# A change to a kernel

A Trainium2 kernel in Tile. Each change is traced through the code before it is run; then its result is given, and at the end why.

## The inputs

From the reference program:

~~~python
kernel_name = 'mk_cond_resid_d2_seqx_r2_c85c95'
~~~

The reference program's inputs, by name, type and shape:

~~~text
x: float32 [8, 512, 512]
cond_1024: float32 [8, 512]
L0_cond_base_layer: float32 [512, 512]
L0_cond_w1: float32 [512, 512]
L0_cond_b1: float32 [512]
L0_cond_w2: float32 [512, 8192]
L0_cond_b2: float32 [8192]
L0_cond_ln_g: float32 [512]
L0_cond_ln_b: float32 [512]
L1_cond_router_W: float32 [1024, 8]
L1_cond_router_bias: float32 [8]
L1_cond_w1: float32 [512, 1024]
L1_cond_w3: float32 [512, 1024]
L1_cond_w2: float32 [1024, 512]
L1_cond_W1e: float32 [8, 512, 512]
L1_cond_W2e: float32 [8, 512, 512]
~~~

## The kernel

This version passes the check below.

~~~python
from contextlib import ExitStack
import concourse.bass as bass
import concourse.tile as tile
from concourse import mybir
from concourse.masks import make_identity
from concourse._compat import with_exitstack
F32 = mybir.dt.float32
F16 = mybir.dt.float16
I32 = mybir.dt.int32
U32 = mybir.dt.uint32
AF = mybir.ActivationFunctionType
ALU = mybir.AluOpType
AX = mybir.AxisListType
P = 128
D = 512
NB = 8
NT = 32
NE = 8
HS = 1024
RANK = 8
NSLOT = 71
PRE = (0, 5, 3, 4, 1)
POST = (2, 6, 7)
LN_EPS = 1e-5
SX = 16.0
SBASE = 16.0
SXA = 64.0
SH = 64.0
SW = 1024.0
SZ = 4.0
SG = 0.25
PASSES = ((0, 0), (0, 1), (1, 0))
@with_exitstack
def cond_resid_kernel(
    ctx: ExitStack,
    tc: tile.TileContext,
    x: bass.AP,
    cond: bass.AP,
    base_layer: bass.AP,
    c_w1: bass.AP,
    c_b1: bass.AP,
    c_w2: bass.AP,
    c_b2: bass.AP,
    ln_g: bass.AP,
    ln_b: bass.AP,
    router_W: bass.AP,
    router_bias: bass.AP,
    s_w1: bass.AP,
    s_w3: bass.AP,
    s_w2: bass.AP,
    W1e: bass.AP,
    W2e: bass.AP,
    out: bass.AP,
):
    nc = tc.nc
    PSUM = bass.MemoryType.PSUM
    xf = x.flatten_outer_dims()
    cst = ctx.enter_context(tc.tile_pool(name="cst", bufs=1, side="left"))
    big = ctx.enter_context(tc.tile_pool(name="big", bufs=1, side="left"))
    dram = ctx.enter_context(tc.tile_pool(name="dram", bufs=1, space=bass.MemoryType.DRAM))
    ps = ctx.enter_context(tc.tile_pool(name="ps", bufs=1, space=PSUM))
    x2d = dram.tile([NT * P, 2 * D], F16, name="x2d")
    bd = dram.tile([NB * 4 * P, D], F32, name="bd")
    yd = dram.tile([NSLOT * P, D], F32, name="yd")
    def bank(tag, bufs, name, shape=(P, 512), dtype=F32):
        return ps.tile(list(shape), dtype, tag=tag, bufs=bufs, name=name)
    def split(hi, lo, src, scale):
        nc.scalar.activation(hi, src, AF.Copy, scale=scale)
        nc.vector.scalar_tensor_tensor(lo, src, scale, hi, op0=ALU.mult, op1=ALU.subtract)
    identF = cst.tile([P, P], F32, name="identF")
    make_identity(nc, identF)
    identH = cst.tile([P, P], F16, name="identH")
    nc.vector.tensor_copy(identH, identF)
    iotaF = cst.tile([P, P], F32, name="iotaF")
    iotaH = cst.tile([P, P], F16, name="iotaH")
    tokF = cst.tile([P, NT], F32, name="tokF")
    ones = cst.tile([P, P], F16, name="ones")
    nc.vector.memset(ones, 1.0)
    tri = cst.tile([P, P], F16, name="tri")
    nc.gpsimd.affine_select(
        out=tri, in_=ones, compare_op=ALU.is_gt, fill=0.0, base=0, pattern=[[1, P]], channel_multiplier=-1
    )
    bias8 = cst.tile([P, NE], F32, name="bias8")
    s_all = cst.tile([P, NT, NE], F32, name="s_all")
    idf = cst.tile([P, NT, 2], F32, name="idf")
    r16 = cst.tile([P, 4, 16], F16, name="r16")
    tb = cst.tile([P, NB, NE], F32, name="tb")
    sl = cst.tile([P, 2, NT], U32, name="sl")
    gate = cst.tile([P, 2, NT], F32, name="gate")
    ids = cst.tile([P, NSLOT], U32, name="ids")
    eidx = cst.tile([1, NSLOT], I32, name="eidx")
    xt = big.tile([P, NB, 4, 2, 4, P], F16, name="xt")
    ws1 = big.tile([P, 2, 4, HS], F16, name="ws1")
    ws3 = big.tile([P, 2, 4, HS], F16, name="ws3")
    ws2 = big.tile([P, 2, 8, D], F16, name="ws2")
    wk = ctx.enter_context(tc.tile_pool(name="wk", bufs=1, side="left", reuse_waits="tile"))
    w2e = xt.rearrange("p e t h c m -> p e (t h c m)").rearrange("p e (h c o) -> p e h c o", h=2, c=4)
    w2st = ws1.rearrange("p a c n -> p (a c n)").bitcast(F32).rearrange("p (n w) -> p n w", n=4)
    w2hl = ws3.rearrange("p a c n -> p (a c n)").rearrange("p (n h w) -> p n h w", n=4, h=2)
    ws2v = ws2.rearrange("p a f o -> p (a f o)")
    xbp = ws2v[:, 0 : NB * 4 * 96].rearrange("p (b c m) -> p b c m", b=NB, c=4)
    y0a = ws2v[:, 4096:8192].bitcast(F32).rearrange("p (t o) -> p t o", t=4)
    def transposed(dst, src):
        nc.sync.dma_start_transpose(dst, src)
    def stile(tag, bufs, name, shape=(P, D), dtype=F32):
        return wk.tile(list(shape), dtype, tag=tag, bufs=bufs, name=name)
    def shared_blocks(blocks):
        prev = None
        def second(lo, hi):
            b, f, a, py, _ = prev
            for t in range(lo, hi):
                for i, (ha, hw) in enumerate(PASSES):
                    nc.tensor.matmul(
                        py[t],
                        a[:, ha, t * P : (t + 1) * P],
                        ws2[:, hw, f, :],
                        start=(f == 0 and i == 0),
                        stop=(f == 7 and i == 2),
                    )
        def finished():
            b, f, _, py, finish = prev
            if f == 7:
                for t in range(4):
                    finish(b, t, py[t])
        py = None
        for b, xsrc, finish in blocks:
            for f in range(8):
                pp = []
                for i, w in enumerate((ws1, ws3)):
                    pp.append(bank(("p1", "p3")[i], 1, f"pp{b}_{f}_{i}"))
                    n = 0
                    for c in range(4):
                        for hw, hx in PASSES:
                            nc.tensor.matmul(
                                pp[i],
                                w[:, hw, c, f * P : (f + 1) * P],
                                xsrc[:, :, hx, c, :],
                                start=(n == 0),
                                stop=(n == 11),
                            )
                            n += 1
                    yield b, f, i
                s = stile("s", 2, f"s{b}_{f}")
                nc.scalar.activation(s, pp[0], AF.Silu, scale=1.0 / SW)
                mark["dve"] = nc.vector.tensor_tensor(s, pp[1], s, op=ALU.mult)
                a = stile("aT", 2, f"a{b}_{f}", (P, 2, D), F16)
                split(a[:, 0, :], a[:, 1, :], s, SG / SW)
                if prev is not None:
                    second(0, 2)
                    yield b, f, 2
                    second(2, 4)
                    finished()
                    yield b, f, 3
                if f == 0:
                    py = [bank("py", 4, f"py{b}_{t}") for t in range(4)]
                prev = (b, f, a, py, finish)
        yield None
        second(0, 4)
        finished()
    mark = {}
    KS = 1.0 / (SG * SW * 3.0)
    def finish_pre(b, t, py):
        r0 = b * 512 + t * P
        xh = stile("fx", 2, f"fxh{b}_{t}", (P, 2, D), F16)
        nc.sync.dma_start(xh.rearrange("p h c -> p (h c)"), x2d[r0 : r0 + P, :])
        acc = stile("fx", 2, f"facc{b}_{t}")
        nc.vector.scalar_tensor_tensor(acc, py, KS, xh[:, 0, :], op0=ALU.mult, op1=ALU.add)
        nc.vector.tensor_tensor(acc, acc, xh[:, 1, :], op=ALU.add)
        nc.sync.dma_start(bd[r0 : r0 + P, :], acc)
    with ExitStack() as c12:
        p12 = c12.enter_context(tc.tile_pool(name="p12", bufs=1, side="right", reuse_waits="tile"))
        y0r = p12.tile([P, 2, 4, D], F32, name="y0r")
        def y0_of(b, t):
            if b == 0:
                return y0a[:, t, :]
            if b < 3:
                return y0r[:, b - 1, t, :]
            v = xt[:, b + 3].rearrange("p t h c m -> p (t h c m)").bitcast(F32)
            return v[:, t * D : (t + 1) * D]
        iotaI = p12.tile([P, P], I32, tag="sz", bufs=4, name="iotaI")
        nc.gpsimd.iota(iotaI, pattern=[[1, P]], base=0, channel_multiplier=0)
        nc.vector.tensor_copy(iotaF, iotaI)
        nc.vector.tensor_copy(iotaH, iotaI)
        tokI = p12.tile([P, NT], I32, tag="sz", bufs=4, name="tokI")
        nc.gpsimd.iota(tokI, pattern=[[P, NT]], base=-2048, channel_multiplier=1)
        nc.vector.tensor_copy(tokF, tokI)
        cond_sb = p12.tile([NB, D], F32, tag="x2", bufs=2, name="cond_sb")
        nc.sync.dma_start(cond_sb, cond)
        gb = p12.tile([NB, 2, D], F32, tag="stg", bufs=3, name="gb")
        nc.sync.dma_start(gb[:, 0, :], ln_g[None, :].to_broadcast([NB, D]))
        nc.sync.dma_start(gb[:, 1, :], ln_b[None, :].to_broadcast([NB, D]))
        b1sb = p12.tile([P, 4], F32, name="b1sb")
        rwsb = p12.tile([P, 8, NE], F32, name="rwsb")
        b2sb = p12.tile([P, 2, 4, RANK], F32, name="b2sb")
        bw = p12.tile([P, 2, 4, D], F16, name="bw")
        def base_weights(h):
            st = w2st[:, h, :].rearrange("p (c o) -> p c o", c=2)
            nc.sync.dma_start(
                st, base_layer[h * 256 : (h + 1) * 256, :].rearrange("(c p) o -> p c o", p=P)
            )
            for i in range(2):
                c = 2 * h + i
                d = st[:, i, c * P : (c + 1) * P]
                nc.vector.scalar_tensor_tensor(d, identF, 2.0, d, op0=ALU.mult, op1=ALU.add)
                split(bw[:, 0, c, :], bw[:, 1, c, :], st[:, i, :], SBASE)
        def x_load(b, h):
            xs = p12.tile([P, 2, D], F32, tag="stg", bufs=3, name=f"xs{b}_{h}")
            r0 = b * 512 + h * 256
            nc.sync.dma_start(xs, xf[r0 : r0 + 256, :].rearrange("(t p) c -> p t c", p=P))
            return xs
        def x_turn(b, h, xs):
            for i in range(2):
                t = 2 * h + i
                pt = bank(("tr", "rs")[t % 2], 1, f"xp{b}_{t}", (P, 4, P))
                for c in range(4):
                    nc.tensor.transpose(pt[:, c, :], xs[:, i, c * P : (c + 1) * P], identF)
                split(xt[:, b, t, 0], xt[:, b, t, 1], pt, SX)
        def x_block(b):
            for h in range(2):
                x_turn(b, h, x_load(b, h))
        def base_mm(po, b, t, stop):
            n = 0
            for c in range(4):
                for hx, hb in PASSES:
                    nc.tensor.matmul(
                        po,
                        xt[:, b, t, hx, c, :],
                        bw[:, hb, c, :],
                        start=(n == 0),
                        stop=(stop and n == 11),
                    )
                    n += 1
        def base_block(b):
            for t in range(4):
                po = bank(("p1", "p3")[t % 2], 1, f"pb{b}_{t}")
                base_mm(po, b, t, True)
                nc.scalar.activation(y0_of(b, t), po, AF.Copy, scale=1.0 / (SX * SBASE))
        xs0 = x_load(0, 0)
        base_weights(0)
        xs1 = x_load(0, 1)
        base_weights(1)
        with nc.allow_non_contiguous_dma(reason="small vectors"):
            nc.sync.dma_start(b1sb, c_b1.rearrange("(c p) -> p c", p=P))
        x_turn(0, 0, xs0)
        x_turn(0, 1, xs1)
        stats = p12.tile([NB, 6], F32, name="stats")
        nc.vector.bn_stats(stats, cond_sb)
        mv = p12.tile([NB, 2], F32, name="mv")
        nc.vector.bn_aggr(mv, stats)
        ve = p12.tile([NB, 1], F32, name="ve")
        nc.vector.tensor_scalar_add(ve, mv[:, 1:2], LN_EPS)
        rec = p12.tile([NB, 1], F32, name="rec")
        nc.vector.reciprocal(rec, ve)
        rs0 = p12.tile([NB, 1], F32, name="rs0")
        nc.scalar.activation(rs0, rec, AF.Sqrt)
        tn = p12.tile([NB, 1], F32, name="tn")
        nc.vector.tensor_mul(tn, rs0, rs0)
        nc.vector.tensor_mul(tn, tn, ve)
        nc.vector.tensor_scalar(tn, tn, -0.5, 1.5, op0=ALU.mult, op1=ALU.add)
        rs = p12.tile([NB, 1], F32, name="rs")
        nc.vector.tensor_mul(rs, rs0, tn)
        ae = p12.tile([NB, D], F32, tag="x2", bufs=2, name="ae")
        nc.vector.tensor_scalar(ae, cond_sb, mv[:, 0:1], rs, op0=ALU.subtract, op1=ALU.mult)
        nc.vector.tensor_mul(ae, ae, gb[:, 0, :])
        nc.vector.tensor_add(ae, ae, gb[:, 1, :])
        cT = p12.tile([P, 2, 4, NB], F32, name="cT")
        pct = bank("py", 4, "pct", (P, 2, 4, NB))
        for i, src in enumerate((ae, cond_sb)):
            for c in range(4):
                nc.tensor.transpose(pct[:, i, c, :], src[:, c * P : (c + 1) * P], identF[:NB, :NB])
        nc.vector.tensor_copy(cT, pct)
        pht = bank("py", 4, "pht", (P, 4, NB))
        for h in range(2):
            st = p12.tile([P, 4, 256], F32, tag="stg", bufs=3, name=f"w1st{h}")
            nc.sync.dma_start(
                st, c_w1[:, h * 256 : (h + 1) * 256].rearrange("(c p) j -> p c j", p=P)
            )
            for i in range(2):
                for c in range(4):
                    nc.tensor.matmul(
                        pht[:, 2 * h + i, :],
                        st[:, c, i * P : (i + 1) * P],
                        cT[:, 0, c, :],
                        start=(c == 0),
                        stop=(c == 3),
                    )
        hF = p12.tile([P, 4, NB], F32, name="hF")
        for j in range(4):
            nc.scalar.activation(hF[:, j, :], pht[:, j, :], AF.Gelu, bias=b1sb[:, j : j + 1])
        h16 = p12.tile([P, 4, 16], F16, name="h16")
        split(h16[:, :, 0:8], h16[:, :, 8:16], hF, SH)
        with nc.allow_non_contiguous_dma(reason="small vectors"):
            nc.sync.dma_start(rwsb, router_W.rearrange("(c p) e -> p c e", p=P))
            nc.sync.dma_start(b2sb, c_b2.rearrange("(a c p r) -> p a c r", a=2, p=P, r=RANK))
        nc.sync.dma_start(bias8, router_bias[None, :].to_broadcast([P, NE]))
        split(r16[:, :, 0:8], r16[:, :, 8:16], rwsb[:, 0:4, :], SW)
        ptl = bank("py", 4, "ptl", (NB, NE))
        for c in range(4):
            nc.tensor.matmul(
                ptl, cT[:, 1, c, :], rwsb[:, 4 + c, :], start=(c == 0), stop=(c == 3)
            )
        tl = p12.tile([NB, NE], F32, name="tl")
        nc.vector.tensor_copy(tl, ptl)
        tld = p12.tile([NB, NB, NE], F32, name="tld")
        nc.vector.tensor_tensor(
            tld,
            tl[:, None, :].to_broadcast([NB, NB, NE]),
            identF[:NB, :NB, None].to_broadcast([NB, NB, NE]),
            op=ALU.mult,
        )
        ones8 = p12.tile([NB, P], F32, name="ones8")
        nc.vector.memset(ones8, 1.0)
        ptb = bank("py", 4, "ptb", (P, NB, NE))
        nc.tensor.matmul(ptb, ones8, tld, start=True, stop=True)
        nc.vector.tensor_copy(tb, ptb)
        pxw = [bank("py", 4, f"pxw{a}", (P, 4, RANK, 16)) for a in range(2)]
        xab = [p12.tile([P, 4 * RANK, NB], F32, tag="sz", bufs=4, name=f"xab{a}") for a in range(2)]
        xap = p12.tile([P, NB, 4, 96], F16, name="xap")
        nc.gpsimd.memset(xap.rearrange("p b c m -> p (b c m)").bitcast(F32), 0.0)
        nc.gpsimd.memset(xbp.rearrange("p b c m -> p (b c m)").bitcast(F32), 0.0)
        xbt = p12.tile([96, NB, D], F16, name="xbt")
        def w2_piece(n):
            a, ch, kc = n // 16, (n // 4) % 4, n % 4
            st, wh = w2st[:, n % 4, :], w2hl[:, n % 4]
            c0 = a * 4096 + ch * 1024
            nc.sync.dma_start(st, c_w2[kc * P : (kc + 1) * P, c0 : c0 + 1024])
            split(wh[:, 0, :], wh[:, 1, :], st, SW)
            for r in range(RANK):
                for hw in range(2):
                    nc.tensor.matmul(
                        pxw[a][:, ch, r, :],
                        wh[:, hw, :].rearrange("p (d r) -> p r d", r=RANK)[:, r, :],
                        h16[:, kc, :],
                        start=(ch == 0 and kc == 0 and r == 0 and hw == 0),
                        stop=(ch == 3 and kc == 3 and r == RANK - 1 and hw == 1),
                        skip_group_check=True,
                    )
        def w2_end(a):
            xr = p12.tile([P, 4 * RANK, NB], F32, tag="x2", bufs=2, name=f"xr{a}")
            nc.vector.tensor_reduce(
                xr, pxw[a].rearrange("p c r (h b) -> p (c r) b h", h=2), AX.X, ALU.add
            )
            nc.vector.scalar_tensor_tensor(
                xab[a],
                xr,
                1.0 / (SH * SW),
                b2sb[:, a].rearrange("p c r -> p (c r)")[:, :, None].to_broadcast([P, 4 * RANK, NB]),
                op0=ALU.mult,
                op1=ALU.add,
            )
            v = xab[a].rearrange("p (c r) b -> p b c r", c=4)
            dst = (xap, xbp)[a]
            hi = dst[:, :, :, 0:8]
            nc.scalar.activation(hi, v, AF.Copy, scale=SXA)
            lo = dst[:, :, :, 8:16] if a == 0 else dst[:, :, :, 64:72]
            for c in range(4):
                nc.vector.scalar_tensor_tensor(
                    lo[:, :, c], v[:, :, c], SXA, hi[:, :, c], op0=ALU.mult, op1=ALU.subtract
                )
            if a == 0:
                for g in (32, 64):
                    nc.vector.tensor_copy(dst[:, :, :, g : g + 16], dst[:, :, :, 0:16])
            else:
                for g in (8, 32, 40):
                    nc.vector.tensor_copy(dst[:, :, :, g : g + 8], hi)
                nc.vector.tensor_copy(dst[:, :, :, 72:80], lo)
                for b in range(NB):
                    pt = bank(("tr", "rs")[b % 2], 1, f"xbtp{b}", (96, 4, P), F16)
                    for c in range(4):
                        nc.tensor.transpose(pt[:, c, :], xbp[:, b, c, :], identH)
                    nc.vector.tensor_copy(xbt[:, b, :], pt.rearrange("p c o -> p (c o)"))
        for b in range(5):
            x_block(b + 1)
            for n in range(8 * b - 1 if b else 0, 8 * b + 7):
                if n < 32:
                    w2_piece(n)
                    if n == 15:
                        w2_end(0)
                    if n == 31:
                        w2_end(1)
            base_block(b)
        szs = {}
        def lowrank_z(b, tag):
            pz = bank(tag, 4 if tag == "py" else 1, f"pz{b}", (96, 512))
            n = 0
            for c in range(4):
                for hx in range(2):
                    nc.tensor.matmul(pz, xap[:, b, c, :], xt[:, b, :, hx, c, :], start=(n == 0), stop=(n == 7))
                    n += 1
            szs[b] = sz = p12.tile([96, 512], F16, tag="sz", bufs=4, name=f"sz{b}")
            k = SZ / (SX * SXA)
            nc.scalar.activation(sz, pz, AF.Copy, scale=k)
            nc.vector.scalar_tensor_tensor(
                sz[32:64, :], pz[32:64, :], k, sz[32:64, :], op0=ALU.mult, op1=ALU.subtract
            )
        def x2_tile(b, t, fused, tag="tr", po=None):
            if po is None:
                po = bank(tag, 1, f"pl{b}_{t}")
                if fused:
                    base_mm(po, b, t, False)
            nc.tensor.matmul(po, szs[b][:, t * P : (t + 1) * P], xbt[:, b, :], start=not fused, stop=True)
            xh = p12.tile([P, 2, D], F16, tag="x2h", bufs=3, name=f"x2h{b}_{t}")
            if fused:
                split(xh[:, 0, :], xh[:, 1, :], po, 1.0 / (SX * SBASE))
            else:
                x2 = p12.tile([P, D], F32, tag="x2", bufs=2, name=f"x2_{b}_{t}")
                nc.vector.scalar_tensor_tensor(
                    x2, po, 1.0 / (SZ * SXA), y0_of(b, t), op0=ALU.mult, op1=ALU.add
                )
                split(xh[:, 0, :], xh[:, 1, :], x2, 1.0)
            r0 = b * 512 + t * P
            xh = xh.rearrange("p h c -> p (h c)")
            transposed(xt[:, b, t].rearrange("p h c m -> p (h c) m"), xh)
            nc.sync.dma_start(x2d[r0 : r0 + P, :], xh)
        def scores(b, t):
            for c in range(4):
                for hx in range(2):
                    nc.tensor.matmul(
                        prt[:, b, t, :],
                        xt[:, b, t, hx, c, :],
                        r16[:, c, :],
                        start=(c == 0 and hx == 0),
                        stop=(c == 3 and hx == 1),
                    )
            if t == 3:
                lg = s_all[:, 4 * b : 4 * b + 4, :]
                nc.vector.tensor_reduce(
                    lg, prt[:, b].rearrange("p t (h e) -> p t e h", h=2), AX.X, ALU.add
                )
                nc.vector.scalar_tensor_tensor(
                    lg,
                    lg,
                    1.0 / SW,
                    tb[:, b : b + 1, :].to_broadcast([P, 4, NE]),
                    op0=ALU.mult,
                    op1=ALU.add,
                )
        def x_late(b, t):
            xs = p12.tile([P, D], F32, tag="stg", bufs=3, name=f"xs{b}_{t}")
            r0 = b * 512 + t * P
            nc.sync.dma_start(xs, xf[r0 : r0 + P, :])
            xh = p12.tile([P, 2, D], F16, tag="x2h", bufs=3, name=f"xh{b}_{t}")
            split(xh[:, 0, :], xh[:, 1, :], xs, SX)
            transposed(
                xt[:, b, t].rearrange("p h c m -> p (h c) m"), xh.rearrange("p h c -> p (h c)")
            )
        def load_shared(n):
            st = p12.tile([P, 1024], F32, tag="stg", bufs=3, name=f"wst{n}")
            if n < 8:
                w, dst, c = (s_w1, ws1, n) if n < 4 else (s_w3, ws3, n - 4)
                nc.sync.dma_start(st, w[c * P : (c + 1) * P, :])
                split(dst[:, 0, c, :], dst[:, 1, c, :], st, SW)
            else:
                f = 2 * (n - 8)
                sv = st.rearrange("p (f o) -> p f o", f=2)
                nc.sync.dma_start(
                    sv, s_w2[f * P : (f + 2) * P, :].rearrange("(f p) o -> p f o", p=P)
                )
                split(ws2[:, 0, f : f + 2, :], ws2[:, 1, f : f + 2, :], sv, SW)
        for n in range(8):
            load_shared(n)
        ctx.enter_context(tc.manual_schedule(engines={mybir.EngineType.PE}))
        pls = [bank("py", 4, f"pl5_{t}") for t in range(2)]
        lowrank_z(0, "tr")
        for t in range(2):
            base_mm(pls[t], 5, t, False)
        lowrank_z(5, "rs")
        for t in range(4):
            x2_tile(0, t, False, ("tr", "rs", "p1", "p3")[t])
        for n in range(8, 12):
            load_shared(n)
        pls += [bank("py", 4, f"pl5_{t}") for t in range(2, 4)]
        for t in range(2, 4):
            base_mm(pls[t], 5, t, False)
        for t in range(4):
            x2_tile(5, t, True, po=pls[t])
        prt = bank("rs", 1, "prt", (P, NB, 4, 16))
        for t in range(4):
            scores(0, t)
        steps = []
        for b, fused in ((3, False), (4, False), (1, False), (2, False), (6, True), (7, True)):
            steps.append((lowrank_z, b, "tr"))
            steps += [(x2_tile, b, t, fused) for t in range(4)]
        late = [(x_late, b, t) for b in (6, 7) for t in range(4)]
        waiting = [(5, t) for t in range(4)]
        flow = shared_blocks([(b, xt[:, b], finish_pre) for b in PRE])
        fresh = []
        while steps or waiting:
            b, f, place = next(flow)
            if place == 0:
                for w in waiting:
                    scores(*w)
                waiting, fresh = fresh, []
            if steps:
                step, *args = steps.pop(0)
                step(*args)
                if step is x2_tile:
                    fresh.append(args[:2])
            if len(steps) <= 20 and late:
                step, *args = late.pop(0)
                step(*args)
            if not steps and not waiting:
                waiting, fresh = fresh, []
    p3 = ctx.enter_context(tc.tile_pool(name="p3", bufs=1, side="right", reuse_waits="tile"))
    w1t = p3.tile([P, NE, 2, 4, D], F16, name="w1t")
    w1v = w1t.rearrange("p e h c o -> p e (h c o)")
    def wtile(tag, bufs, name, shape=(P, D), dtype=F32):
        return p3.tile(list(shape), dtype, tag=tag, bufs=bufs, name=name)
    def dispatch():
        spare = w1v[:, 6:8].rearrange("p e n -> p (e n)")
        A, B = (
            spare[:, n : n + 1024].bitcast(F32).rearrange("p (a n) -> p a n", a=2)
            for n in (5120, 6144)
        )
        C = spare[:, 7168:8192].rearrange("p (a n) -> p a n", a=4)
        cn, sc = A[:, 0, :], A[:, 1, :]
        slm, tmp = B[:, 0, :], B[:, 1, :]
        nc.scalar.activation(s_all, s_all, AF.Sigmoid)
        sel = A[:, 0, :].rearrange("p (t e) -> p t e", e=NE)
        nc.vector.tensor_tensor(
            sel, s_all, bias8[:, None, :].to_broadcast([P, NT, NE]), op=ALU.add
        )
        mx = A[:, 1, :].rearrange("p (t e) -> p t e", e=NE)
        ix = B[:, 0, :].rearrange("p (t e) -> p t e", e=NE).bitcast(U32)
        for t in range(NT):
            nc.vector.max(mx[:, t, :], sel[:, t, :])
            nc.vector.max_index(ix[:, t, :], mx[:, t, :], sel[:, t, :])
        nc.vector.tensor_copy(idf, ix[:, :, 0:2])
        te = lambda a: a.rearrange("p (t e) -> p t e", e=NE)
        et = lambda a: a.rearrange("p (e t) -> p e t", t=NT)
        for k in range(2):
            nc.vector.tensor_tensor(
                te(C[:, k, :]),
                iotaF[:, None, 0:NE].to_broadcast([P, NT, NE]),
                idf[:, :, k : k + 1].to_broadcast([P, NT, NE]),
                op=ALU.is_equal,
            )
        nc.vector.tensor_add(C[:, 2, :], C[:, 0, :], C[:, 1, :])
        yield
        pd = bank("tr", 1, "pd", (P, 2, 256))
        nc.tensor.matmul(pd[:, 0, :], tri, C[:, 2, :], start=True, stop=True)
        nc.tensor.matmul(pd[:, 1, :], ones, C[:, 2, :], start=True, stop=True)
        nc.vector.tensor_copy(et(cn), te(pd[:, 1, :]).rearrange("p t e -> p e t"))
        nc.vector.tensor_tensor_scan(sc, cn, cn, 0.0, op0=ALU.add, op1=ALU.max)
        d8 = cst.tile([P, 6, NE], F32, name="d8")
        send, ne, nt, tinc, adj = (d8[:, i, :] for i in range(5))
        nc.vector.tensor_copy(send, et(sc)[:, :, NT - 1])
        nc.vector.tensor_copy(ne[:, 0:1], send[:, 0:1])
        nc.vector.tensor_tensor(ne[:, 1:], send[:, 1:], send[:, : NE - 1], op=ALU.subtract)
        n8 = cst.tile([P, NE], I32, name="n8")
        nc.vector.tensor_scalar_add(n8, ne, 127.0)
        nc.vector.tensor_single_scalar(n8, n8, 7, op=ALU.logical_shift_right)
        nc.vector.tensor_copy(nt, n8)
        nc.vector.tensor_tensor_scan(tinc, nt, nt, 0.0, op0=ALU.add, op1=ALU.max)
        nc.vector.tensor_tensor(adj, tinc, nt, op=ALU.subtract)
        nc.vector.scalar_tensor_tensor(adj, adj, 128.0, ne, op0=ALU.mult, op1=ALU.add)
        nc.vector.tensor_tensor(adj, adj, send, op=ALU.subtract)
        nc.vector.tensor_tensor(sc, sc, cn, op=ALU.subtract)
        nc.vector.tensor_tensor(
            et(sc), et(sc), adj[:, :, None].to_broadcast([P, NE, NT]), op=ALU.add
        )
        nc.vector.tensor_tensor(
            te(slm), te(pd[:, 0, :]), et(sc).rearrange("p e t -> p t e"), op=ALU.add
        )
        E = wtile("xg", 2, "dE", (P, 8, 2, NT))
        slf, sk = E[:, 0], E[:, 1]
        qrf, den = E[:, 2:4], E[:, 4:6].rearrange("p a b t -> p (a b) t")
        qr = E[:, 6:8].bitcast(U32)
        for k in range(2):
            nc.vector.tensor_tensor(tmp, slm, C[:, k, :], op=ALU.mult)
            nc.vector.tensor_reduce(slf[:, k, :], te(tmp), AX.X, ALU.add)
        nc.vector.tensor_copy(sl, slf)
        nc.vector.tensor_single_scalar(qr[:, 0], sl, 7, op=ALU.logical_shift_right)
        nc.vector.tensor_single_scalar(qr[:, 1], sl, 127, op=ALU.bitwise_and)
        nc.vector.tensor_copy(qrf, qr)
        cmp = (
            B[0:1].rearrange("p a b -> p (a b)").bitcast(F16)[:, : NSLOT * NE]
        ).rearrange("p (j e) -> p j e", e=NE)
        nc.vector.tensor_tensor(
            cmp,
            iotaF[0:1, 0:NSLOT, None].to_broadcast([1, NSLOT, NE]),
            tinc[0:1, None, :].to_broadcast([1, NSLOT, NE]),
            op=ALU.is_ge,
        )
        ef = C[0:1, 3, :].bitcast(F32)[:, :NSLOT]
        nc.vector.tensor_reduce(ef, cmp, AX.X, ALU.add)
        nc.vector.tensor_scalar_min(eidx, ef, float(NE - 1))
        rt = w1v[:, 4:6].rearrange("p e (n m) -> p (e n) m", m=P)
        qt = spare[:, : 2 * NT * NSLOT]
        qt = qt.rearrange("p (n j) -> p n j", j=NSLOT)
        H = NT // 2
        for k in range(2):
            for i in range(2):
                n0, ts = k * NT + i * H, slice(i * H, (i + 1) * H)
                nc.vector.tensor_tensor(
                    rt[:, n0 : n0 + H],
                    iotaH[:, None, :].to_broadcast([P, H, P]),
                    qrf[:, 1, k, ts, None].to_broadcast([P, H, P]),
                    op=ALU.is_equal,
                )
                q = qt[:, n0 : n0 + H]
                nc.vector.tensor_tensor(
                    q,
                    iotaH[:, None, :NSLOT].to_broadcast([P, H, NSLOT]),
                    qrf[:, 0, k, ts, None].to_broadcast([P, H, NSLOT]),
                    op=ALU.is_equal,
                )
                nc.vector.tensor_tensor(
                    q, q, tokF[:, ts, None].to_broadcast([P, H, NSLOT]), op=ALU.mult
                )
        for k in range(2):
            nc.vector.tensor_tensor(
                tmp, s_all.rearrange("p t e -> p (t e)"), C[:, k, :], op=ALU.mult
            )
            nc.vector.tensor_reduce(sk[:, k, :], te(tmp), AX.X, ALU.add)
        nc.vector.tensor_add(den[:, 0], sk[:, 0], sk[:, 1])
        nc.vector.tensor_scalar_add(den[:, 1], den[:, 0], 1e-9)
        nc.vector.reciprocal(den[:, 2], den[:, 1])
        nc.vector.tensor_single_scalar(den[:, 1], den[:, 0], 1e-9, op=ALU.is_gt)
        nc.vector.tensor_scalar(den[:, 3], den[:, 1], -0.5, 0.5, op0=ALU.mult, op1=ALU.add)
        nc.vector.tensor_mul(den[:, 2], den[:, 2], den[:, 1])
        for k in range(2):
            nc.vector.tensor_mul(gate[:, k, :], sk[:, k, :], den[:, 2])
            nc.vector.tensor_add(gate[:, k, :], gate[:, k, :], den[:, 3])
        nc.vector.tensor_scalar_mul(gate, gate, 1.0 / 3.0)
        yield
        pa = bank("tr", 1, "pa", (P, NSLOT))
        for n in range(2 * NT):
            nc.tensor.matmul(pa, rt[:, n], qt[:, n], start=(n == 0), stop=(n == 2 * NT - 1))
        nc.vector.tensor_scalar_add(ids, pa, 2048.0)
    def load_expert(src, dst, e, c):
        st = wtile("hT", 3, f"est{e}_{c}")
        nc.sync.dma_start(st, src[e, c * P : (c + 1) * P, :])
        split(dst[:, e, 0, c, :], dst[:, e, 1, c, :], st, SW)
    def ex_gather(j, xT):
        xg = wtile("xg", 2, f"xg{j}", (P, 2 * D), F16)
        nc.gpsimd.indirect_dma_start(
            out=xg,
            out_offset=None,
            in_=x2d,
            in_offset=bass.IndirectOffsetOnAxis(ap=ids[:, j : j + 1], axis=0),
        )
        transposed(xT.rearrange("p h c m -> p (h c) m"), xg)
        return xT
    sort = dispatch()
    next(sort)
    loads = [(W1e, w1t, e, c) for e in range(4) for c in range(4)]
    loads += [(W2e, w2e, e, c) for e in POST for c in range(4)]
    tail = [(W1e, w1t, e, c) for e in range(4, NE) for c in range(4)]
    xts = {}
    count = 0
    while True:
        at = next(flow)
        if at is None:
            break
        b, f, place = at
        count += 1
        if count == 8:
            next(sort)
        if count == 44:
            next(sort, None)
            loads += tail
        if f == 1 and place == 0 and b != PRE[0]:
            done = PRE[PRE.index(b) - 1]
            loads += [(W2e, w2e, done, c) for c in range(4)]
            if b == PRE[-1]:
                xts[0] = ex_gather(0, wtile("hT", 3, "xgt0", (P, 2, 4, P), F16))
        if place in (1, 3) and loads:
            load_expert(*loads.pop(0))
    while loads:
        load_expert(*loads.pop(0))
    def ex_mm(po, lhs, w, ev):
        n = 0
        for c in range(4):
            for hx, hw in PASSES:
                nc.tensor.matmul(
                    po,
                    lhs[:, hx, c, :],
                    w[:, bass.ds(ev, 1), hw, c, :].rearrange("p a o -> p (a o)"),
                    start=(n == 0),
                    stop=(n == 11),
                )
                n += 1
    LAG = 2
    hts, evs = {}, {}
    for j in range(NSLOT + LAG):
        if j + 1 < NSLOT:
            xT = stile("aT", 2, f"xgt{j + 1}", (P, 2, 4, P), F16)
            xts[j + 1] = ex_gather(j + 1, xT)
        if j < NSLOT:
            evs[j] = nc.tensor.value_load(eidx[0:1, j : j + 1], min_val=0, max_val=NE - 1)
            ph = bank(("p1", "p3")[j % 2], 1, f"ph{j}")
            ex_mm(ph, xts.pop(j), w1t, evs[j])
            g = stile("s", 2, f"g{j}")
            nc.scalar.activation(g, ph, AF.Gelu, scale=1.0 / SW)
            hh = stile("fx", 2, f"hh{j}", (P, 2, D), F16)
            split(hh[:, 0, :], hh[:, 1, :], g, 1.0)
            hts[j] = wtile("hT", 3, f"ht{j}", (P, 2, 4, P), F16)
            transposed(
                hts[j].rearrange("p h c m -> p (h c) m"), hh.rearrange("p h c -> p (h c)")
            )
        if j == 0:
            for _ in flow:
                pass
            for c in range(4):
                load_expert(W2e, w2e, PRE[-1], c)
        if j >= LAG:
            i = j - LAG
            po = bank("py", 4, f"pe{i}")
            ex_mm(po, hts.pop(i), w2e, evs.pop(i))
            y = stile("s", 2, f"y{i}")
            nc.scalar.activation(y, po, AF.Copy, scale=1.0 / SW)
            nc.sync.dma_start(yd[i * P : (i + 1) * P, :], y)
    np_ = len(POST)
    rows = w1v[:, np_:].rearrange("p e n -> p (e n)").bitcast(F32).rearrange(
        "p (n o) -> p n o", o=D
    )
    nrow = [0]
    def row():
        nrow[0] += 1
        return rows[:, 8 + (nrow[0] - 1) % (4 * (NE - np_) - 8), :]
    def fetch(n):
        ys = []
        if n // 4 in POST:
            acc = rows[:, POST.index(n // 4) % 2 * 4 + n % 4, :]
            xh = row().bitcast(F16)
            nc.sync.dma_start(xh, x2d[n * P : (n + 1) * P, :])
            nc.gpsimd.tensor_tensor(acc, xh[:, 0:D], xh[:, D : 2 * D], op=ALU.add)
        else:
            acc = row()
            nc.sync.dma_start(acc, bd[n * P : (n + 1) * P, :])
        for k in range(2):
            y = row()
            nc.gpsimd.indirect_dma_start(
                out=y,
                out_offset=None,
                in_=yd,
                in_offset=bass.IndirectOffsetOnAxis(ap=sl[:, k, n : n + 1], axis=0),
            )
            ys.append(y)
        return n, acc, ys
    def add_experts(n, acc, ys):
        with tc.issue_after(mark["dve"].ins):
            for k in range(2):
                nc.vector.scalar_tensor_tensor(
                    acc, ys[k], gate[:, k, n : n + 1], acc, op0=ALU.mult, op1=ALU.add
                )
    def result(n, acc):
        nc.sync.dma_start(out[n * P : (n + 1) * P, :], acc)
    accs = {}
    def finish_post(b, t, py):
        n = b * 4 + t
        acc = accs.pop(n)
        nc.vector.scalar_tensor_tensor(acc, py, KS, acc, op0=ALU.mult, op1=ALU.add)
        result(n, acc)
    for i, b in enumerate(POST):
        for t in range(4):
            r0 = b * 512 + t * P
            transposed(
                w1v[:, i, t * 1024 : (t + 1) * 1024].rearrange("p (i m) -> p i m", m=P),
                x2d[r0 : r0 + P, :],
            )
    pre = [4 * b + t for b in PRE for t in range(4)]
    queue = pre[:6] + [4 * POST[0] + t for t in range(4)] + pre[6:13]
    queue += [4 * POST[1] + t for t in range(4)] + pre[13:]
    queue += [4 * POST[2] + t for t in range(4)]
    turned = [w1v[:, i].rearrange("p (t h c m) -> p t h c m", t=4, h=2, c=4) for i in range(3)]
    fetched = []
    places = 0
    for at in shared_blocks([(b, turned[i], finish_post) for i, b in enumerate(POST)]):
        if at is None:
            continue
        places += 1
        if places % 2 == 0 and queue:
            fetched.append(fetch(queue.pop(0)))
        if places % 2 == 1 and (len(fetched) > 3 or fetched and not queue):
            n, acc, ys = fetched.pop(0)
            add_experts(n, acc, ys)
            if n // 4 in POST:
                accs[n] = acc
            else:
                result(n, acc)
    assert not queue and not fetched
_INS = [
    "x",
    "cond_1024",
    "L0_cond_base_layer",
    "L0_cond_w1",
    "L0_cond_b1",
    "L0_cond_w2",
    "L0_cond_b2",
    "L0_cond_ln_g",
    "L0_cond_ln_b",
    "L1_cond_router_W",
    "L1_cond_router_bias",
    "L1_cond_w1",
    "L1_cond_w3",
    "L1_cond_w2",
    "L1_cond_W1e",
    "L1_cond_W2e",
]
_OUTS = [((NT * P, D), "float32")]
def kernel(**inputs):
    import numpy as _np
    import concourse.bacc as _bacc
    import concourse.tile as _tile
    from concourse import mybir as _mybir
    from concourse.bass_utils import run_bass_kernel_spmd as _run
    nc = _bacc.Bacc("TRN2", target_bir_lowering=False, num_devices=1)
    arrays, args = {}, []
    for name in _INS:
        a = _np.ascontiguousarray(inputs[name])
        arrays[f"in_{name}_dram"] = a
        args.append(
            nc.dram_tensor(
                f"in_{name}_dram", a.shape, _mybir.dt.from_np(a.dtype), kind="ExternalInput"
            ).ap()
        )
    for i, (shape, dtype) in enumerate(_OUTS):
        dt = _mybir.dt.from_np(_np.dtype(dtype))
        args.append(nc.dram_tensor(f"out_{i}_dram", shape, dt, kind="ExternalOutput").ap())
    with _tile.TileContext(nc) as tc:
        cond_resid_kernel(tc, *args)
    r = _run(nc, [arrays], core_ids=[0])
    return r.results[0]["out_0_dram"].reshape(NB, NT * P // NB, D)
~~~

## The check

Each version is built for the chip and then run in the instruction-level simulator with its race detector on. The run must end, and the outputs must be finite and agree with the reference within bounds. A version can fail by a data race, a semaphore race, a deadlock, NaN or inf, wrong values, a read of memory that it has not written, or a refusal by the build. The simulator fills memory that was never written with NaN and refuses most reads of bytes that still belong to an earlier tile. Tile gives a tile its slot at its first write; tiles of one tag take their slots in the order in which the code first writes them, while other ready work may be reordered; a deadlock over slots is found when the kernel is built.

## Change 1, to the kernel above

~~~diff
--- before.py
+++ after.py
@@ -159,14 +159,20 @@
         finished()
     mark = {}
     KS = 1.0 / (SG * SW * 3.0)
+    rest = {}
+    def preload(b, t):
+        if t < 4:
+            rest[b, t] = wtile("xg", 2, f"rest{b}_{t}", (P, 2 * D), F16)
+            r0 = b * 512 + t * P
+            nc.sync.dma_start(rest[b, t], x2d[r0 : r0 + P, :])
     def finish_pre(b, t, py):
         r0 = b * 512 + t * P
-        xh = stile("fx", 2, f"fxh{b}_{t}", (P, 2, D), F16)
-        nc.sync.dma_start(xh.rearrange("p h c -> p (h c)"), x2d[r0 : r0 + P, :])
+        xh = rest.pop((b, t))
         acc = stile("fx", 2, f"facc{b}_{t}")
-        nc.vector.scalar_tensor_tensor(acc, py, KS, xh[:, 0, :], op0=ALU.mult, op1=ALU.add)
-        nc.vector.tensor_tensor(acc, acc, xh[:, 1, :], op=ALU.add)
+        nc.vector.scalar_tensor_tensor(acc, py, KS, xh[:, 0:D], op0=ALU.mult, op1=ALU.add)
+        nc.vector.tensor_tensor(acc, acc, xh[:, D : 2 * D], op=ALU.add)
         nc.sync.dma_start(bd[r0 : r0 + P, :], acc)
+        preload(b, t + 2)
     with ExitStack() as c12:
         p12 = c12.enter_context(tc.tile_pool(name="p12", bufs=1, side="right", reuse_waits="tile"))
         y0r = p12.tile([P, 2, 4, D], F32, name="y0r")
@@ -177,11 +183,11 @@
                 return y0r[:, b - 1, t, :]
             v = xt[:, b + 3].rearrange("p t h c m -> p (t h c m)").bitcast(F32)
             return v[:, t * D : (t + 1) * D]
-        iotaI = p12.tile([P, P], I32, tag="sz", bufs=4, name="iotaI")
+        iotaI = p12.tile([P, P], I32, tag="sz", bufs=6, name="iotaI")
         nc.gpsimd.iota(iotaI, pattern=[[1, P]], base=0, channel_multiplier=0)
         nc.vector.tensor_copy(iotaF, iotaI)
         nc.vector.tensor_copy(iotaH, iotaI)
-        tokI = p12.tile([P, NT], I32, tag="sz", bufs=4, name="tokI")
+        tokI = p12.tile([P, NT], I32, tag="sz", bufs=6, name="tokI")
         nc.gpsimd.iota(tokI, pattern=[[P, NT]], base=-2048, channel_multiplier=1)
         nc.vector.tensor_copy(tokF, tokI)
         cond_sb = p12.tile([NB, D], F32, tag="x2", bufs=2, name="cond_sb")
@@ -314,7 +320,7 @@
         nc.tensor.matmul(ptb, ones8, tld, start=True, stop=True)
         nc.vector.tensor_copy(tb, ptb)
         pxw = [bank("py", 4, f"pxw{a}", (P, 4, RANK, 16)) for a in range(2)]
-        xab = [p12.tile([P, 4 * RANK, NB], F32, tag="sz", bufs=4, name=f"xab{a}") for a in range(2)]
+        xab = [p12.tile([P, 4 * RANK, NB], F32, tag="sz", bufs=6, name=f"xab{a}") for a in range(2)]
         xap = p12.tile([P, NB, 4, 96], F16, name="xap")
         nc.gpsimd.memset(xap.rearrange("p b c m -> p (b c m)").bitcast(F32), 0.0)
         nc.gpsimd.memset(xbp.rearrange("p b c m -> p (b c m)").bitcast(F32), 0.0)
@@ -369,6 +375,20 @@
                     for c in range(4):
                         nc.tensor.transpose(pt[:, c, :], xbp[:, b, c, :], identH)
                     nc.vector.tensor_copy(xbt[:, b, :], pt.rearrange("p c o -> p (c o)"))
+        szs = {}
+        def lowrank_z(b, tag="py", bufs=4):
+            pz = bank(tag, bufs, f"pz{b}", (96, 512))
+            n = 0
+            for c in range(4):
+                for hx in range(2):
+                    nc.tensor.matmul(pz, xap[:, b, c, :], xt[:, b, :, hx, c, :], start=(n == 0), stop=(n == 7))
+                    n += 1
+            szs[b] = sz = p12.tile([96, 512], F16, tag="sz", bufs=6, name=f"sz{b}")
+            k = SZ / (SX * SXA)
+            nc.scalar.activation(sz, pz, AF.Copy, scale=k)
+            nc.vector.scalar_tensor_tensor(
+                sz[32:64, :], pz[32:64, :], k, sz[32:64, :], op0=ALU.mult, op1=ALU.subtract
+            )
         for b in range(5):
             x_block(b + 1)
             for n in range(8 * b - 1 if b else 0, 8 * b + 7):
@@ -379,20 +399,12 @@
                     if n == 31:
                         w2_end(1)
             base_block(b)
-        szs = {}
-        def lowrank_z(b, tag):
-            pz = bank(tag, 4 if tag == "py" else 1, f"pz{b}", (96, 512))
-            n = 0
-            for c in range(4):
-                for hx in range(2):
-                    nc.tensor.matmul(pz, xap[:, b, c, :], xt[:, b, :, hx, c, :], start=(n == 0), stop=(n == 7))
-                    n += 1
-            szs[b] = sz = p12.tile([96, 512], F16, tag="sz", bufs=4, name=f"sz{b}")
-            k = SZ / (SX * SXA)
-            nc.scalar.activation(sz, pz, AF.Copy, scale=k)
-            nc.vector.scalar_tensor_tensor(
-                sz[32:64, :], pz[32:64, :], k, sz[32:64, :], op0=ALU.mult, op1=ALU.subtract
-            )
+            if b == 2:
+                lowrank_z(0)
+                lowrank_z(1)
+            if b >= 2:
+                lowrank_z(b)
+        lowrank_z(5)
         def x2_tile(b, t, fused, tag="tr", po=None):
             if po is None:
                 po = bank(tag, 1, f"pl{b}_{t}")
@@ -459,12 +471,9 @@
                 split(ws2[:, 0, f : f + 2, :], ws2[:, 1, f : f + 2, :], sv, SW)
         for n in range(8):
             load_shared(n)
-        ctx.enter_context(tc.manual_schedule(engines={mybir.EngineType.PE}))
         pls = [bank("py", 4, f"pl5_{t}") for t in range(2)]
-        lowrank_z(0, "tr")
         for t in range(2):
             base_mm(pls[t], 5, t, False)
-        lowrank_z(5, "rs")
         for t in range(4):
             x2_tile(0, t, False, ("tr", "rs", "p1", "p3")[t])
         for n in range(8, 12):
@@ -475,19 +484,18 @@
         for t in range(4):
             x2_tile(5, t, True, po=pls[t])
         prt = bank("rs", 1, "prt", (P, NB, 4, 16))
-        for t in range(4):
-            scores(0, t)
+        ctx.enter_context(tc.manual_schedule(engines={mybir.EngineType.PE}))
         steps = []
         for b, fused in ((3, False), (4, False), (1, False), (2, False), (6, True), (7, True)):
-            steps.append((lowrank_z, b, "tr"))
+            if fused:
+                steps.append((lowrank_z, b, "tr", 1))
             steps += [(x2_tile, b, t, fused) for t in range(4)]
         late = [(x_late, b, t) for b in (6, 7) for t in range(4)]
-        waiting = [(5, t) for t in range(4)]
+        waiting = [(b, t) for b in (0, 5) for t in range(4)]
+        fresh = []
         flow = shared_blocks([(b, xt[:, b], finish_pre) for b in PRE])
-        fresh = []
-        while steps or waiting:
-            b, f, place = next(flow)
-            if place == 0:
+        for b, f, place in flow:
+            if place == 0 or f == 7 and place > 0:
                 for w in waiting:
                     scores(*w)
                 waiting, fresh = fresh, []
@@ -496,11 +504,13 @@
                 step(*args)
                 if step is x2_tile:
                     fresh.append(args[:2])
-            if len(steps) <= 20 and late:
+            if len(steps) <= 17 and late:
                 step, *args = late.pop(0)
                 step(*args)
-            if not steps and not waiting:
-                waiting, fresh = fresh, []
+            if (f, place) == (7, 3):
+                break
+        for w in waiting + fresh:
+            scores(*w)
     p3 = ctx.enter_context(tc.tile_pool(name="p3", bufs=1, side="right", reuse_waits="tile"))
     w1t = p3.tile([P, NE, 2, 4, D], F16, name="w1t")
     w1v = w1t.rearrange("p e h c o -> p e (h c o)")
@@ -525,6 +535,8 @@
         for t in range(NT):
             nc.vector.max(mx[:, t, :], sel[:, t, :])
             nc.vector.max_index(ix[:, t, :], mx[:, t, :], sel[:, t, :])
+            if t % 8 == 7:
+                yield
         nc.vector.tensor_copy(idf, ix[:, :, 0:2])
         te = lambda a: a.rearrange("p (t e) -> p t e", e=NE)
         et = lambda a: a.rearrange("p (e t) -> p e t", t=NT)
@@ -536,12 +548,14 @@
                 op=ALU.is_equal,
             )
         nc.vector.tensor_add(C[:, 2, :], C[:, 0, :], C[:, 1, :])
-        yield
+        for _ in range(4):
+            yield
         pd = bank("tr", 1, "pd", (P, 2, 256))
         nc.tensor.matmul(pd[:, 0, :], tri, C[:, 2, :], start=True, stop=True)
         nc.tensor.matmul(pd[:, 1, :], ones, C[:, 2, :], start=True, stop=True)
         nc.vector.tensor_copy(et(cn), te(pd[:, 1, :]).rearrange("p t e -> p e t"))
         nc.vector.tensor_tensor_scan(sc, cn, cn, 0.0, op0=ALU.add, op1=ALU.max)
+        yield
         d8 = cst.tile([P, 6, NE], F32, name="d8")
         send, ne, nt, tinc, adj = (d8[:, i, :] for i in range(5))
         nc.vector.tensor_copy(send, et(sc)[:, :, NT - 1])
@@ -555,6 +569,7 @@
         nc.vector.tensor_tensor(adj, tinc, nt, op=ALU.subtract)
         nc.vector.scalar_tensor_tensor(adj, adj, 128.0, ne, op0=ALU.mult, op1=ALU.add)
         nc.vector.tensor_tensor(adj, adj, send, op=ALU.subtract)
+        yield
         nc.vector.tensor_tensor(sc, sc, cn, op=ALU.subtract)
         nc.vector.tensor_tensor(
             et(sc), et(sc), adj[:, :, None].to_broadcast([P, NE, NT]), op=ALU.add
@@ -562,13 +577,15 @@
         nc.vector.tensor_tensor(
             te(slm), te(pd[:, 0, :]), et(sc).rearrange("p e t -> p t e"), op=ALU.add
         )
-        E = wtile("xg", 2, "dE", (P, 8, 2, NT))
+        yield
+        E = A.rearrange("p a (n k t) -> p (a n) k t", k=2, t=NT)
         slf, sk = E[:, 0], E[:, 1]
         qrf, den = E[:, 2:4], E[:, 4:6].rearrange("p a b t -> p (a b) t")
         qr = E[:, 6:8].bitcast(U32)
         for k in range(2):
             nc.vector.tensor_tensor(tmp, slm, C[:, k, :], op=ALU.mult)
             nc.vector.tensor_reduce(slf[:, k, :], te(tmp), AX.X, ALU.add)
+        yield
         nc.vector.tensor_copy(sl, slf)
         nc.vector.tensor_single_scalar(qr[:, 0], sl, 7, op=ALU.logical_shift_right)
         nc.vector.tensor_single_scalar(qr[:, 1], sl, 127, op=ALU.bitwise_and)
@@ -585,12 +602,13 @@
         ef = C[0:1, 3, :].bitcast(F32)[:, :NSLOT]
         nc.vector.tensor_reduce(ef, cmp, AX.X, ALU.add)
         nc.vector.tensor_scalar_min(eidx, ef, float(NE - 1))
+        yield
         rt = w1v[:, 4:6].rearrange("p e (n m) -> p (e n) m", m=P)
         qt = spare[:, : 2 * NT * NSLOT]
         qt = qt.rearrange("p (n j) -> p n j", j=NSLOT)
-        H = NT // 2
+        H = NT // 4
         for k in range(2):
-            for i in range(2):
+            for i in range(4):
                 n0, ts = k * NT + i * H, slice(i * H, (i + 1) * H)
                 nc.vector.tensor_tensor(
                     rt[:, n0 : n0 + H],
@@ -598,6 +616,7 @@
                     qrf[:, 1, k, ts, None].to_broadcast([P, H, P]),
                     op=ALU.is_equal,
                 )
+                yield
                 q = qt[:, n0 : n0 + H]
                 nc.vector.tensor_tensor(
                     q,
@@ -608,11 +627,13 @@
                 nc.vector.tensor_tensor(
                     q, q, tokF[:, ts, None].to_broadcast([P, H, NSLOT]), op=ALU.mult
                 )
+                yield
         for k in range(2):
             nc.vector.tensor_tensor(
                 tmp, s_all.rearrange("p t e -> p (t e)"), C[:, k, :], op=ALU.mult
             )
             nc.vector.tensor_reduce(sk[:, k, :], te(tmp), AX.X, ALU.add)
+        yield
         nc.vector.tensor_add(den[:, 0], sk[:, 0], sk[:, 1])
         nc.vector.tensor_scalar_add(den[:, 1], den[:, 0], 1e-9)
         nc.vector.reciprocal(den[:, 2], den[:, 1])
@@ -623,7 +644,8 @@
             nc.vector.tensor_mul(gate[:, k, :], sk[:, k, :], den[:, 2])
             nc.vector.tensor_add(gate[:, k, :], gate[:, k, :], den[:, 3])
         nc.vector.tensor_scalar_mul(gate, gate, 1.0 / 3.0)
-        yield
+        for _ in range(6):
+            yield
         pa = bank("tr", 1, "pa", (P, NSLOT))
         for n in range(2 * NT):
             nc.tensor.matmul(pa, rt[:, n], qt[:, n], start=(n == 0), stop=(n == 2 * NT - 1))
@@ -643,30 +665,31 @@
         transposed(xT.rearrange("p h c m -> p (h c) m"), xg)
         return xT
     sort = dispatch()
-    next(sort)
     loads = [(W1e, w1t, e, c) for e in range(4) for c in range(4)]
     loads += [(W2e, w2e, e, c) for e in POST for c in range(4)]
     tail = [(W1e, w1t, e, c) for e in range(4, NE) for c in range(4)]
     xts = {}
-    count = 0
-    while True:
-        at = next(flow)
+    preload(PRE[0], 0)
+    preload(PRE[0], 1)
+    for at in flow:
         if at is None:
             break
         b, f, place = at
-        count += 1
-        if count == 8:
-            next(sort)
-        if count == 44:
-            next(sort, None)
+        if (f, place) == (7, 0):
+            preload(b, 0)
+            preload(b, 1)
+        if next(sort, 0) == 0:
             loads += tail
+            tail = []
         if f == 1 and place == 0 and b != PRE[0]:
             done = PRE[PRE.index(b) - 1]
             loads += [(W2e, w2e, done, c) for c in range(4)]
-            if b == PRE[-1]:
-                xts[0] = ex_gather(0, wtile("hT", 3, "xgt0", (P, 2, 4, P), F16))
         if place in (1, 3) and loads:
             load_expert(*loads.pop(0))
+    assert not tail
+    preload(PRE[-1], 2)
+    preload(PRE[-1], 3)
+    xts[0] = ex_gather(0, wtile("hT", 3, "xgt0", (P, 2, 4, P), F16))
     while loads:
         load_expert(*loads.pop(0))
     def ex_mm(po, lhs, w, ev):
~~~

### Trace

1. Hunks in order.
- `rest`/`preload`: a new writer of tag `"xg"` (2 slots of 2048 B); `finish_pre` reads `rest.pop((b, t))` instead of an `fx` tile and then calls `preload(b, t + 2)`.
- `iotaI`, `tokI`, `xab`: tag `sz` goes from 4 to 6 slots.
- `lowrank_z` moves up, on bank tag `py`, and is called for blocks 0-5 inside and after the `for b in range(5)` loop.
- `manual_schedule` on PE is entered later, after `prt`.
- Steps: `lowrank_z` is kept only for blocks 6 and 7; late x starts at 17 steps left; the loop breaks at `(7, 3)`; leftover scores follow it.
- `dispatch`: many yields, `E` aliased onto `A`, `H = NT // 4`.
- Flow loop: preloads at `(7, 0)`, and `tail` appended when the sort ends; after the loop come `preload(PRE[-1], 2)`, `preload(PRE[-1], 3)` and `ex_gather(0, ...)`.

2. Name order. `preload` uses `wtile`, which is defined only after p12 closes. Is it called earlier? `finished()` acts only when `prev` has f = 7. The first loop breaks at block 0 `(7, 3)`, where `prev` is (0, 6). So `finish_pre` first runs in the second loop, at block 5, f = 0, after `wtile` exists. Breaking out of a `for` does not close `flow`, which is still referenced. Closed.

3. Space. `sz` grows by 2 x 1024 B. Left side: `big` 114688, `wk` 12288, `cst` about 5200, together about 132176. p12: `y0r` 16384, `sz` 6144, `x2` 4096, `stg` 12288, `bw` 8192, `xap` 6144, `xbt` 8192, `x2h` 6144 and about 2000 of small tiles, giving roughly 69600. The sum is near 201800, against about 208 KiB (212992) usable per the Trainium skill's SBUF page. p3 is 65536 + 4096 + 6144 = 75776, total about 207950, and the diff does not enlarge it: `"xg"` was already 2 x 2048 B. It fits.

4. `lowrank_z` moved early. Is `xap` complete at b = 2? The range there is 15..22 and n = 15 calls `w2_end(0)`, which writes all of `xap`, so `lowrank_z(0)` comes after it. `sz` first writes run: iotaI, tokI, xab0, sz0, sz1, sz2, sz3, xab1 (n = 31, at b = 4), sz4, sz5. sz3, xab1 and sz4 take the slots of iotaI, tokI and xab0, whose readers are already coded. sz5 needs sz0's release by `x2_tile(0, t)`. PE is not yet in manual order at that place, and `x2_tile(0, t)` uses banks `tr`, `rs`, `p1`, `p3`, so it does not need sz5. Banks of `py`: pz5, pl5_0 and pl5_1 coexist with a fourth. No cycle.

5. Steps. 26 steps (24 tiles + 2 lowrank); block 0 offers 2 + 7 x 4 = 30 places, so all run. Does `x_late` destroy y0? y0 of blocks 3 and 4 lives in `xt[:, 6]` and `xt[:, 7]`; their eight `x2_tile` calls are the first eight steps. After the ninth, 17 remain and late starts. Trips 9-16 issue all eight late loads; `lowrank_z(6)` is step 17. The order holds. Scores not met inside the loop are done by `for w in waiting + fresh`.

6. `E` over `A`. `A` held `cn` and `sc`; their last reader is the `slm` add, which precedes `E`'s first write. `cmp` covers 1136 B of `B`, and the last `slm` reads precede it; `tmp` is rewritten before its later use. `H = 8` over four trips still covers 32 columns. The sort yields about 36 times in about 128 places, so `assert not tail` holds. Closed.

7. `"xg"` slots, first trips. `preload(0, 0)` and `preload(0, 1)` take both slots. At block 5, f = 0, `finish_pre(0, 0)` pops (0, 0), reads it, then calls `preload(0, 2)`, which waits on that read; t = 1 likewise for (0, 3). t = 2 and 3 pop those. The readers come earlier in code than the waiting writers and the PE work they need (`second(...)`) also precedes. A middle trip, at block 5 `(7, 0)`: `preload(5, 0)` and `preload(5, 1)` take both slots, and are read at block 3, f = 0. It works.

8. Last trip, b = 1. At `(7, 0)`, `preload(1, 0)` and `preload(1, 1)` take both slots. The next item after f = 7 is `yield None`, and the loop breaks there. `second(0, 4)` and `finished()` for block 1 lie behind that yield and run only at `if j == 0: for _ in flow`. Yet next in code come `preload(PRE[-1], 2)`, `preload(PRE[-1], 3)` and `ex_gather(0, ...)`, each needing a new `"xg"` slot. Who frees them? rest(1,0) and rest(1,1) are read only in `finish_pre(1, 0)` and `finish_pre(1, 1)`.

9. Can those reads happen first? They read `py`, finished by the PE matmuls of `second(0, 4)`. In code order PE does, at j = 0: `value_load`, then `ex_mm(ph, xts.pop(0), ...)`, then the flow's `second(0, 4)`. PE is under `manual_schedule`, entered on `ctx` and never left, so its coded order stands. `ex_mm` reads `xts[0]`, transposed from xg0, gathered into `"xg"`. xg0's first write follows those of the second pair of rest tiles in tag order, and all wait for a slot of rest(1,0) or rest(1,1).
The cycle: xg0 gather -> slot -> `finish_pre(1, 0)` on Vector -> `second(0, 4)` on PE -> `ex_mm` for j = 0 earlier on PE -> xg0 gather. Nothing in it can be first.

10. Does the repeat of `preload(1, 2)` inside `finish_pre(1, 0)` break the cycle? It puts a fresh tile into `rest`, leaving the first copy unread, so the first copy could be released after its own DMA. That DMA still needs a slot held by rest(1,0) or rest(1,1). Even without those two extra preloads, xg0 would meet the same two held slots. The cycle stands.

11. Weighing. Space, names, aliasing and early low-rank work close. The cycle over the two `"xg"` slots follows from coded order alone, on every schedule that keeps PE in order, and such a deadlock over slots is found when the kernel is built. The forecast is a deadlock at the end of the PRE blocks.

Verdict before the run: it deadlocks (chance of passing: 4 in 100).

### Result

The version deadlocked.

~~~text
DeadlockException: Deadlock detected!
Tile rest1_2_4565 (needed by I-4566, InstDMACopy from kernel.py::167) is waiting for a slot of tag 'xg' of pool 'p3' (bufs=2); all of that tag's slots are held by rest1_0_4530, rest1_1_4532.
If the tiles on a line above must be live at the same time, raise bufs= for their tag or give some of them another tag.
  line 845, in kernel: with _tile.TileContext(nc) as tc:
~~~

## Trying a fix

Steps 8 and 9 found this fault: rest1_2_4565, needed by I-4566, is the after-loop `preload(PRE[-1], 2)`, and rest1_0_4530 and rest1_1_4532 hold both slots of tag 'xg' (bufs=2). Gather 0 must precede those holders, and each remaining half must load only from `finish_pre`.

~~~diff
--- before.py
+++ after.py
@@ -677,4 +677,6 @@
         b, f, place = at
         if (f, place) == (7, 0):
+            if b == PRE[-1]:
+                xts[0] = ex_gather(0, wtile("hT", 3, "xgt0", (P, 2, 4, P), F16))
             preload(b, 0)
             preload(b, 1)
@@ -688,7 +690,4 @@
             load_expert(*loads.pop(0))
     assert not tail
-    preload(PRE[-1], 2)
-    preload(PRE[-1], 3)
-    xts[0] = ex_gather(0, wtile("hT", 3, "xgt0", (P, 2, 4, P), F16))
     while loads:
         load_expert(*loads.pop(0))
~~~

xg0 now frees its slot through its transpose, so PE passes `ex_mm` for j = 0 and reaches `second(0, 4)`. `finish_pre` then frees slots for xg1, rest1_2 and rest1_3. The sort needs about 37 of 128 places, so `ids` exists by then. xgt0 holds one of three `hT` slots, leaving two for weight loads; no space is added. A hidden race or value fault elsewhere in the large change remains the main risk. Chance of passing: 85 in 100.

The patched version passed the check.

The run confirms that the earlier gather and the removed preloads, tried together, clear the deadlock; the patched version was not run on a chip. The patch cures the fault and gives up only the late gather and two duplicate preloads. "Gather 0 must precede those holders" is too strong: preceding rest1_1 would do, since its transpose frees the slot. "each remaining half" should read rest1_2 and rest1_3, which are row tiles. Its "must load only from `finish_pre`" is too strong as well: by the code, with gather 0 moved, the two preloads after the loop would wait for holders whose release PE can reach, so they would be redundant but would not close this cycle. That variant was not run.

## Why change 1 failed

The rule is that a tag's tiles are first written in code order; `manual_schedule` likewise keeps PE in coded order. A tile that PE needs before the work that lets the holders go must therefore be first written before such holders fill every slot of its tag.

In the first kernel the residual rows used `stile("fx", ...)`, and xg0 was gathered in block 1 at f = 1, so no rest tile held `"xg"`.

On a chip. The build stops while the instructions are being ordered, so no program exists and nothing reaches a chip.

The trace in hindsight. Steps 8 and 9 decided it. Step 10 holds too: without the two extra preloads xg0 would still meet two held slots.

Step 4 is false in "sz5 needs sz0's release by `x2_tile(0, t)`". xab1's readers all lie in `w2_end(1)`, so sz5 can take that slot; sz0 to sz5 are six tiles for six slots. Step 4 is also too wide in saying that `w2_end(0)` writes all of `xap`: it writes columns 0-15, 32-47 and 64-79 of each 96, and the memset coded before it writes the rest, so `lowrank_z(0)` still finds `xap` complete.

The other counts recompute: 26 steps, 30 places, 36 yields, 128 places, 75776 B for p3. The pass of the patched version settles the doubts on space, on the moved `lowrank_z` and on `E` over `A`, as far as this check goes.

To carry over. When a tag with few slots gains prefetched tiles, check whether their readers sit behind a generator's final yield, and whether an engine held in coded order must first consume another tile of that same tag.
